# A change to a kernel

A Trainium2 kernel in raw Bass. Each change is traced through the code before it is run; then its result is given, and at the end why.

## The inputs

The reference program's inputs, by name, type and shape:

~~~text
L0_attn_y_all: float32 [2, 2048, 256]
L0_attn_Wq: float32 [256, 256]
L0_attn_bq: float32 [256]
L0_attn_Wk: float32 [256, 256]
L0_attn_bk: float32 [256]
L0_attn_Wv: float32 [256, 256]
L0_attn_bv: float32 [256]
L0_attn_Wo: float32 [256, 256]
L0_attn_bo: float32 [256]
L0_ffn_W_r: float32 [256, 256]
L0_ffn_W_k: float32 [256, 256]
L0_ffn_W_v: float32 [256, 256]
L0_ffn_mu_r: float32 [256]
L0_ffn_mu_k: float32 [256]
~~~

## The kernel

This version passes the check below. Parts that the changes do not touch are left out, as marked.

~~~python
import concourse.bass as bass
from concourse import mybir
from contextlib import ExitStack
def attention_channel_mix_block(nc, y, wq, bq, wk, bk, wv, bv, wo, bo, w_r, w_k, w_v, mu_r, mu_k, out):
    f32, f32r = mybir.dt.float32, mybir.dt.float32r
    ALU, ACT = mybir.AluOpType, mybir.ActivationFunctionType
    B, T, C = y.shape
    P = 128
    KC = C // P
    TG = 4
    GW = TG * P
    GB = T // GW
# ... lines 13 to 18 stand in the diff
    def width(G, c, p):
        return (p + 1) * P if c == G % GB else GW
    y_t = y.rearrange("b (n p) c -> p (b n) c", p=P)
    out_t = out.rearrange("b (n p) c -> p (b n) c", p=P)
    ctx = ExitStack()
    with ctx:
        def sb(name, shape, dt=f32):
            return ctx.enter_context(nc.sbuf_tensor(name, shape, dt))
        def sem(name):
            return ctx.enter_context(nc.semaphore(name))
        x_in = sb("x_in", [P, 2, TG, C])
        xhat = sb("xhat", [P, TG, C])
# ... lines 31 to 37 stand in the diff
        e_row = sb("e_row", [P, T])
        DIAG = [P * (p * (p + 1) // 2) for p in range(TG + 1)]
        e_diag = sb("e_diag", [P, DIAG[TG]])
        e_col = sb("e_col", [P, TG])
        prob = sb("prob", [P, 2, GW])
        pT_hi, pT_lo = sb("pT_hi", [P, 2, GW], f32r), sb("pT_lo", [P, 2, GW], f32r)
        hT = sb("hT", [P, 2, KC, GW + 1])
# ... lines 45 to 50 stand in the diff
        ffn_hi, ffn_lo = sb("ffn_hi", [P, 3, KC, C], f32r), sb("ffn_lo", [P, 3, KC, C], f32r)
        cols = sb("cols", [P, 8, KC])
        BQ, BK, BV, MU_R, MU_K, OM_R, OM_K = range(7)
        smalls = sb("smalls", [P, 8])
        bkq = sb("bkq", [P, KC])
        e_const = sb("e_const", [P, 1])
        b_out = sb("b_out", [P, C])
        ident = sb("ident", [P, P])
        minus_half = sb("minus_half", [P, TG])
        stats = sb("stats", [P, TG, 6])
        mean_var = sb("mean_var", [P, TG, 2])
        var_eps = sb("var_eps", [P, TG])
        rstd = sb("rstd", [P, TG])
        stats2 = sb("stats2", [P, TG, 6])
        mean_var2 = sb("mean_var2", [P, TG, 2])
        var_eps2 = sb("var_eps2", [P, TG])
        rstd2 = sb("rstd2", [P, TG])
        row_max = sb("row_max", [P, 2, TG])
        neg_max = sb("neg_max", [P, TG])
        alpha = sb("alpha", [P, TG])
        row_sum = sb("row_sum", [P, TG])
        part_sum = sb("part_sum", [P, TG])
        inv_sum = sb("inv_sum", [P, TG])
        raw_k, raw_q = h_out[:, 0:2, :], h_out[:, 2:4, :]
        raw_v, raw_o = x1[:, 0:2, :], x1[:, 2:4, :]
        raw_ffn = mix[:, 0:3, :].rearrange("p m (k c) -> p m k c", k=KC)
# ... lines 77 to 101 stand in the diff
        def store(sp, G):
            for i in range(2):
                sp.wait_ge(out_ready, 2 * G + i + 1)
                t = G * TG + 2 * i
                sp.dma_start(out_t[:, t:t + 2, :], h_out[:, 2 * i:2 * i + 2, :]).then_inc(stored, 16)
        @block.sync
        def _(sp):
            sp.dma_start(raw_k, halves(wk)).then_inc(w_loaded, 16)
            sp.dma_start(raw_q, halves(wq)).then_inc(w_loaded, 16)
            sp.dma_start(x_in[:, 0], y_t[:, 0:TG, :]).then_inc(x_loaded[0], 16)
# ... lines 112 to 123 left out
            store(sp, NG - 1)
            sp.wait_ge(stored, 32 * NG)
        @block.gpsimd
        def _(pool):
            g = nc.gpsimd
            g.memset(ident[:], 0.0).then_inc(const_ready, 1)
            g.memset(minus_half[:], -0.5).then_inc(const_ready, 1)
# ... lines 131 to 155 stand in the diff
                    w = (p + 1) * P
# ... lines 157 to 178 stand in the diff
            a = nc.scalar
            with nc.allow_non_contiguous_dma(reason="vectors of 256 numbers, once"):
                for i, vec in enumerate((bq, bk, bv, mu_r, mu_k)):
                    sc.dma_start(cols[:, i, :], vec.rearrange("(k p) -> p k", p=P)).then_inc(col_loaded, 16)
            for i, (dst, src) in enumerate(((wkT, bank_g[0]), (wqT, bank_g[1]), (wvT, bank_s[0]))):
                sc.wait_ge(fold_ready, i + 1)
                a.activation(dst, src[:].rearrange("p (k c) -> p k c", k=KC), ACT.Copy).then_inc(fold_moved, 1)
            def high(dst, src, done, **kw):
                a.activation(dst, src, ACT.Copy, **kw).then_inc(done, 1)
# ... lines 188 to 190 left out
            def kT_part(G, h):
                sc.wait_ge(kT_ready, KC * G + h + 1)
                if G == 0 and h == 0:
                    sc.wait_ge(fold_split, 3)
                g0 = (G % GB) * GW
                a.activation(kT_hi[:, h, g0:g0 + GW], bank_s[h][:], ACT.Identity, bias=bkq[:, h:h + 1]).then_inc(kT_high, 1)
            def v_part(G, t):
                sc.wait_ge(v_ready, TG * G + t + 1)
                high(v_hi[:, (G % GB) * TG + t, :], (bank_p + bank_o)[t][:, 0:C], v_high)
# ... lines 200 to 206 stand in the diff
            high(wkq_hi[:], bank_s[1][:].rearrange("p (k c) -> p k c", k=KC), fold_moved, scale=SCALE)
            sc.wait_ge(fold_ready, 5)
            for h in range(KC):
                high(wvo_hi[:, h, 0:C], (bank_o[0], bank_o[1])[h][:, 0:C], fold_moved)
            sc.wait_ge(fold_ready, 6)
            high(wvo_hi[:, :, C:C + 1], bank_p[0][:, 0:KC].rearrange("p (k a) -> p k a", a=1), fold_moved, scale=SCALE)
            for h in range(KC):
                kT_part(0, h)
# ... lines 215 to 251 stand in the diff
                def mu_part(j):
                    h, mu = j % KC, (MU_K, MU_R)[j // KC]
                    sc.wait_ge(hT_copied, KC * G + h + 1)
                    high(mix[:, j], hT[:, G % 2, h, 1:GW + 1], mu_done, scale=cols[:, mu, h:h + 1])
                def mix_part(j):
                    sc.wait_ge(mixed, 2 * KC * G + j + 1)
                    high(mix_hi[:, j], mix[:, j], mix_high)
# ... lines 259 to 311 stand in the diff
            def kT_part(G, h):
                dve.wait_ge(kT_high, KC * G + h + 1)
                g0 = (G % GB) * GW
                v.scalar_tensor_tensor(kT_lo[:, h, g0:g0 + GW], bank_s[h][:], bkq[:, h:h + 1],
                                       kT_hi[:, h, g0:g0 + GW].bitcast(f32), ALU.add, ALU.subtract).then_inc(kT_split, 1)
            def v_part(G, t):
                dve.wait_ge(v_high, TG * G + t + 1)
                bank, tile = (bank_p + bank_o)[t], (G % GB) * TG + t
                last = v.tensor_scalar(e_col[:, t:t + 1], bank[:, C:C + 1], e_const[:, 0:1], None, ALU.add)
# ... lines 321 to 331 stand in the diff
            for h in range(KC):
                xT_part(0, h)
            dve.wait_ge(fold_moved, 4)
            v.scalar_tensor_tensor(wkq_lo[:], bank_s[1][:].rearrange("p (k c) -> p k c", k=KC), SCALE,
                                   wkq_hi[:].bitcast(f32), ALU.mult, ALU.subtract).then_inc(fold_split, 1)
            dve.wait_ge(fold_moved, 6)
            for h in range(KC):
                last = v.tensor_tensor(wvo_lo[:, h, 0:C], bank_o[h][:, 0:C], wvo_hi[:, h, 0:C].bitcast(f32), ALU.subtract)
            dve.wait_ge(fold_moved, 7)
            v.scalar_tensor_tensor(wvo_lo[:, :, C:C + 1], bank_p[0][:, 0:KC].rearrange("p (k a) -> p k a", a=1), SCALE,
                                   wvo_hi[:, :, C:C + 1].bitcast(f32), ALU.mult, ALU.subtract).then_inc(fold_split, 1)
            v.tensor_scalar(e_const[:], bank_p[0][:, 2 * KC:2 * KC + 1], SCALE, None, ALU.mult)
            v.tensor_scalar(bkq[:], bank_p[0][:, KC:2 * KC], SCALE, None, ALU.mult).then_inc(fold_split, 1)
            dve.wait_ge(fold_ready, 7)
            v.tensor_tensor(b_out[:], bank_p[1][:, 0:C], bo_rows, ALU.add).then_inc(bias_ready, 1)
            for h in range(KC):
# ... lines 348 to 436 stand in the diff
                    v.scalar_tensor_tensor(mix[:, j], hT[:, G % 2, h, 0:GW], cols[:, om, h:h + 1], mix[:, j],
                                           ALU.mult, ALU.add).then_inc(mixed, 1)
# ... lines 439 to 455 stand in the diff
            mm = nc.tensor.matmul
            def product(dst, parts):
                last = None
                for n, (a_hi, a_lo, b_hi, b_lo) in enumerate(parts):
                    end = n == len(parts) - 1
                    mm(dst, a_hi, b_hi, start=n == 0, stop=False)
                    mm(dst, a_hi, b_lo, start=False, stop=False)
                    last = mm(dst, a_lo, b_hi, start=False, stop=end)
                return last
# ... lines 465 to 471 stand in the diff
                    for t in range(TG):
                        last = nc.tensor.transpose(bank_g[h][:, t * P:(t + 1) * P], xhat[:, t, h * P:(h + 1) * P], ident[:])
                    last.then_inc(xT_ready, 1)
            def kT(G):
                pe.wait_ge(xT_split, KC * (G + 1))
                for h in range(KC):
                    project(bank_s[h][:], wkq_hi, wkq_lo, slice(h * P, (h + 1) * P), xT_hi, xT_lo).then_inc(kT_ready, 1)
            def vv(G):
                if G > 0:
                    pe.wait_ge(o_added, FIRST[G])
                for t in range(TG):
                    rows = slice(t * P, (t + 1) * P)
                    product((bank_p + bank_o)[t][:, 0:C + 2],
                            [(xT_hi[:, k, rows], xT_lo[:, k, rows], wvo_hi[:, k, :], wvo_lo[:, k, :]) for k in range(KC)])\
# ... lines 486 to 530 stand in the diff
                for d in range(KC):
                    for k in range(KC):
                        last = nc.tensor.transpose(bank[:, d * C + k * P:d * C + (k + 1) * P], raw[:, k, d * P:(d + 1) * P], ident[:])
                last.then_inc(fold_ready, 1)
            pe.wait_ge(fold_moved, 3)
            xT(0)
            for h in range(KC):
                for d in range(KC):
                    last = mm(bank_s[1][:, h * C:(h + 1) * C], wkT[:, d, h * P:(h + 1) * P], wqT[:, d, :], start=d == 0, stop=d == KC - 1)
# ... lines 540 to 545 left out
            for dst, left, vec in ((0, wkT, BQ), (KC, wqT, BK)):
                for h in range(KC):
                    for d in range(KC):
                        last = mm(bank_p[0][:, dst + h:dst + h + 1], left[:, d, h * P:(h + 1) * P], cols[:, vec, d:d + 1],
                                  start=d == 0, stop=d == KC - 1)
            for d in range(KC):
                last = mm(bank_p[0][:, 2 * KC:2 * KC + 1], cols[:, BK, d:d + 1].to_broadcast([P, P]), cols[:, BQ, d:d + 1],
                          start=d == 0, stop=d == KC - 1)
            last.then_inc(fold_ready, 1)
            for d in range(KC):
                last = mm(bank_p[1][:, 0:C], cols[:, BV, d:d + 1].to_broadcast([P, P]), raw_o[:, d, :], start=d == 0, stop=d == KC - 1)
            last.then_inc(fold_ready, 1)
            pe.wait_ge(fold_split, 1)
            kT(0)
            pe.wait_ge(fold_split, 3)
# ... lines 561 to 570 stand in the diff
                                                   raw_ffn[:, i, d, k * P:(k + 1) * P], ident[:])
# ... lines 572 to 622 stand in the diff
_INS = ["L0_attn_y_all", "L0_attn_Wq", "L0_attn_bq", "L0_attn_Wk", "L0_attn_bk", "L0_attn_Wv", "L0_attn_bv", "L0_attn_Wo",
        "L0_attn_bo", "L0_ffn_W_r", "L0_ffn_W_k", "L0_ffn_W_v", "L0_ffn_mu_r", "L0_ffn_mu_k"]
def kernel(**inputs):
# ... lines 626 to 640 left out
~~~

## The check

Each version is built for the chip and then run in the instruction-level simulator with its race detector on. The run must end, and the outputs must be finite and agree with the reference within bounds. A version can fail by a data race, a semaphore race, a deadlock, NaN or inf, wrong values, a read of memory that it has not written, or a refusal by the build. The simulator fills memory that was never written with NaN and refuses most reads of bytes that still belong to an earlier tile.

## Change 1, to the kernel above

~~~diff
--- before.py
+++ after.py
@@ -13,6 +13,7 @@
     NG = B * GB
     SCALE = float(C) ** -0.5
     MASKED = -3.0e38
+    FFN_SCALE = (1.0, 1.0, 0.5)
     EPS = 1e-5
     STEPS = [[(c, p) for c in range(g + 1) for p in range(TG)] for g in (G % GB for G in range(NG))]
     FIRST = [sum(len(s) for s in STEPS[:G]) for G in range(NG + 1)]
@@ -31,7 +32,7 @@
         o_sum = sb("o_sum", [P, TG, C])
         x1 = sb("x1", [P, TG, C])
         h_out = sb("h_out", [P, TG, C])
-        sig = sb("sig", [P, TG, C])
+        gate = sb("gate", [P, TG, C])
         xT_hi, xT_lo = sb("xT_hi", [P, KC, GW], f32r), sb("xT_lo", [P, KC, GW], f32r)
         kT_hi, kT_lo = sb("kT_hi", [P, KC, T], f32r), sb("kT_lo", [P, KC, T], f32r)
         v_hi, v_lo = sb("v_hi", [P, T // P, C], f32r), sb("v_lo", [P, T // P, C], f32r)
@@ -45,6 +46,7 @@
         mix = sb("mix", [P, 2 * KC, GW])
         mix_hi, mix_lo = sb("mix_hi", [P, 2 * KC, GW], f32r), sb("mix_lo", [P, 2 * KC, GW], f32r)
         act = sb("act", [P, KC, GW])
+        relu = sb("relu", [P, GW])
         act_hi, act_lo = sb("act_hi", [P, KC, GW], f32r), sb("act_lo", [P, KC, GW], f32r)
         wkq_hi, wkq_lo = sb("wkq_hi", [P, KC, C], f32r), sb("wkq_lo", [P, KC, C], f32r)
         wvo_hi, wvo_lo = sb("wvo_hi", [P, KC, C + 2], f32r), sb("wvo_lo", [P, KC, C + 2], f32r)
@@ -77,25 +79,25 @@
         wkT = act[:, 0, :].rearrange("p (k c) -> p k c", k=KC)
         wqT = act[:, 1, :].rearrange("p (k c) -> p k c", k=KC)
         wvT = prob[:, 1, :].rearrange("p (k c) -> p k c", k=KC)
-        bo_rows = sig[:, 0, :]
+        bo_rows = gate[:, 0, :]
         bank_s, bank_p, bank_o, bank_g = [
             [ctx.enter_context(nc.psum_tensor(f"{n}{i}", [P, GW], f32)) for i in range(2)] for n in ("S", "PT", "O", "G")]
-        ffn_bank = (bank_g[1], bank_s[0], bank_s[1])
+        ffn_bank = (bank_g[0], bank_g[1], bank_g[0])
         x_loaded = [sem(f"x_loaded{i}") for i in range(2)]
         (w_loaded, col_loaded, ffn_loaded, stored, const_ready, fold_ready, fold_moved, fold_split,
          bias_ready, ffn_ready, ffn_high, ffn_split, om_ready, stat1, var1_ready, eps1_ready, rstd1_ready, xhat_ready, xb_ready,
          xT_ready, xT_high, xT_split, kT_ready, kT_high, kT_split, v_ready, v_high, v_split, ecol_ready,
          e_ready, e_copied, mask_ready, s_ready, s_used, nmax_ready, exp_done, alpha_done, pT_ready, pT_high,
          pT_split, sum_done, inv_ready, o_ready, o_added, x1_ready, stat2, var2_ready, eps2_ready, rstd2_ready,
-         h_ready, hT_ready, hT_copied, prev_ready, mu_done, mixed, mix_high, mix_split, k_ready, k_relu,
-         squared, act_high, act_split, r_ready, r_exp, sig_plus, sig_ready, ff_ready, ff_used, out_ready) = [sem(n) for n in (
+         h_ready, hT_ready, hT_copied, prev_ready, mu_done, mixed, mix_high, xk_split, xr_split, k_ready, k_relu,
+         squared, act_high, act_split, r_ready, gate_ready, ff_ready, ff_used, out_ready) = [sem(n) for n in (
             "w_loaded col_loaded ffn_loaded stored const_ready fold_ready fold_moved fold_split "
             "bias_ready ffn_ready ffn_high ffn_split om_ready stat1 var1_ready eps1_ready rstd1_ready xhat_ready xb_ready "
             "xT_ready xT_high xT_split kT_ready kT_high kT_split v_ready v_high v_split ecol_ready "
             "e_ready e_copied mask_ready s_ready s_used nmax_ready exp_done alpha_done pT_ready pT_high "
             "pT_split sum_done inv_ready o_ready o_added x1_ready stat2 var2_ready eps2_ready rstd2_ready "
-            "h_ready hT_ready hT_copied prev_ready mu_done mixed mix_high mix_split k_ready k_relu "
-            "squared act_high act_split r_ready r_exp sig_plus sig_ready ff_ready ff_used out_ready").split()]
+            "h_ready hT_ready hT_copied prev_ready mu_done mixed mix_high xk_split xr_split k_ready k_relu "
+            "squared act_high act_split r_ready gate_ready ff_ready ff_used out_ready").split()]
         block = ctx.enter_context(nc.Block())
         def halves(w):
             return w.rearrange("(k p) c -> p k c", p=P)
@@ -131,25 +133,29 @@
             pool.wait_ge(const_ready, 2)
             g.affine_select(out=ident[:], in_=ident[:], compare_op=ALU.not_equal, fill=1.0, base=0,
                             pattern=[[-1, P]], channel_multiplier=1).then_inc(const_ready, 1)
-            def rsqrt(mv, ve, rs, ready, eps_done, done, G):
-                pool.wait_ge(ready, G + 1)
-                g.tensor_scalar(ve[:], mv[:, :, 1], EPS, None, ALU.add).then_inc(eps_done, 1)
-                pool.wait_ge(eps_done, G + 1)
-                g.tensor_tensor(rs[:], ve[:], minus_half[:], ALU.pow).then_inc(done, 1)
+            def rsqrt(mv, ve, rs, ready, eps_done, done, count, tiles):
+                pool.wait_ge(ready, count)
+                g.tensor_scalar(ve[:, tiles], mv[:, tiles, 1], EPS, None, ALU.add).then_inc(eps_done, 1)
+                pool.wait_ge(eps_done, count)
+                g.tensor_tensor(rs[:, tiles], ve[:, tiles], minus_half[:, tiles], ALU.pow).then_inc(done, 1)
+            def rsqrt1(G):
+                rsqrt(mean_var, var_eps, rstd, var1_ready, eps1_ready, rstd1_ready, G + 1, slice(0, TG))
+            def rsqrt2(G, p):
+                rsqrt(mean_var2, var_eps2, rstd2, var2_ready, eps2_ready, rstd2_ready, TG * G + p + 1, slice(p, p + 1))
             def add_bias(G):
-                pool.wait_ge(xhat_ready, G + 1)
+                pool.wait_ge(xhat_ready, TG * (G + 1))
                 pool.wait_ge(bias_ready, 1)
                 for t in range(TG):
                     last = g.tensor_tensor(x_in[:, G % 2, t, :], x_in[:, G % 2, t, :], b_out[:], ALU.add)
                 last.then_inc(xb_ready, 1)
-            rsqrt(mean_var, var_eps, rstd, var1_ready, eps1_ready, rstd1_ready, 0)
+            rsqrt1(0)
             add_bias(0)
             def add_and_release(G):
                 for i in range(2):
                     pool.wait_ge(ff_used, 2 * G + i + 1)
                     s = slice(2 * i, 2 * i + 2)
                     g.tensor_tensor(h_out[:, s, :], h_out[:, s, :], x1[:, s, :], ALU.add).then_inc(out_ready, 1)
-            for G in range(NG):
+            def masks(G):
                 pool.wait_ge(e_copied, G + 1)
                 e0 = (G % GB) * GW
                 for p in range(TG):
@@ -157,22 +163,22 @@
                     g.affine_select(out=e_diag[:, DIAG[p]:DIAG[p] + w], in_=e_row[:, e0:e0 + w],
                                     compare_op=ALU.is_ge, fill=MASKED, base=p * P,
                                     pattern=[[-1, w]], channel_multiplier=1).then_inc(mask_ready, 1)
+            masks(0)
+            for G in range(NG):
                 if G > 0:
                     add_and_release(G - 1)
                 if G + 1 < NG:
-                    rsqrt(mean_var, var_eps, rstd, var1_ready, eps1_ready, rstd1_ready, G + 1)
+                    rsqrt1(G + 1)
                     add_bias(G + 1)
-                rsqrt(mean_var2, var_eps2, rstd2, var2_ready, eps2_ready, rstd2_ready, G)
-                for j in range(2 * KC):
+                for p in range(TG):
+                    rsqrt2(G, p)
+                if G + 1 < NG:
+                    masks(G + 1)
+                for h in range(KC):
+                    j = KC + h
                     pool.wait_ge(mix_high, 2 * KC * G + j + 1)
                     g.tensor_tensor(mix_lo[:, j], mix[:, j], mix_hi[:, j].bitcast(f32), ALU.subtract)\
-                        .then_inc(mix_split, 1)
-                for h in range(KC):
-                    pool.wait_ge(act_high, KC * G + h + 1)
-                    g.tensor_tensor(act[:, h], act[:, h], act[:, h], ALU.mult).then_inc(squared, 1)
-                    pool.wait_ge(squared, KC * G + h + 1)
-                    g.tensor_tensor(act_lo[:, h], act[:, h], act_hi[:, h].bitcast(f32), ALU.subtract)\
-                        .then_inc(act_split, 1)
+                        .then_inc(xr_split, 1)
             add_and_release(NG - 1)
         @block.scalar
         def _(sc):
@@ -200,7 +206,21 @@
             def e_part(G):
                 sc.wait_ge(e_ready, G + 1)
                 g0 = (G % GB) * GW
-                high(e_row[:, g0:g0 + GW], bank_g[0][:], e_copied)
+                high(e_row[:, g0:g0 + GW], bank_p[0][:], e_copied)
+            def exps(G, i):
+                c, p = STEPS[G][i]
+                w, s = width(G, c, p), FIRST[G] + i
+                sc.wait_ge(nmax_ready, s + 1)
+                acc = row_sum if c == 0 else part_sum
+                a.activation(prob[:, s % 2, 0:w], prob[:, s % 2, 0:w], ACT.Exp, bias=neg_max[:, p:p + 1],
+                             accum_out=acc[:, p:p + 1]).then_inc(exp_done, 1)
+                if c > 0:
+                    a.activation(alpha[:, p:p + 1], row_max[:, (c - 1) % 2, p:p + 1], ACT.Exp,
+                                 bias=neg_max[:, p:p + 1])
+            def pT_part(G, i):
+                w, s = width(G, *STEPS[G][i]), FIRST[G] + i
+                sc.wait_ge(pT_ready, s + 1)
+                high(pT_hi[:, s % 2, 0:w], bank_p[s % 2][:, 0:w], pT_high)
             for h in range(KC):
                 xT_part(0, h)
             sc.wait_ge(fold_ready, 4)
@@ -215,37 +235,27 @@
             for t in range(TG):
                 v_part(0, t)
             e_part(0)
+            exps(0, 0)
+            exps(0, 1)
             for i in range(3):
                 sc.wait_ge(ffn_ready, i + 1)
-                high(ffn_hi[:, i], ffn_bank[i][:].rearrange("p (k c) -> p k c", k=KC), ffn_high)
+                high(ffn_hi[:, i], ffn_bank[i][:].rearrange("p (k c) -> p k c", k=KC), ffn_high, scale=FFN_SCALE[i])
             for G in range(NG):
-                steps, base = STEPS[G], FIRST[G]
-                n = len(steps)
+                n = len(STEPS[G])
                 for i in range(n + 1):
-                    if i < n:
-                        c, p = steps[i]
-                        w = width(G, c, p)
-                        s = base + i
-                        sc.wait_ge(nmax_ready, s + 1)
-                        acc = row_sum if c == 0 else part_sum
-                        a.activation(prob[:, s % 2, 0:w], prob[:, s % 2, 0:w], ACT.Exp, bias=neg_max[:, p:p + 1],
-                                     accum_out=acc[:, p:p + 1]).then_inc(exp_done, 1)
-                        if c > 0:
-                            a.activation(alpha[:, p:p + 1], row_max[:, (c - 1) % 2, p:p + 1], ACT.Exp,
-                                         bias=neg_max[:, p:p + 1])
                     if i == n and G + 1 < NG:
                         xT_part(G + 1, 0)
                     if i >= 1:
-                        c, p = steps[i - 1]
-                        w = width(G, c, p)
-                        s = base + i - 1
-                        sc.wait_ge(pT_ready, s + 1)
-                        high(pT_hi[:, s % 2, 0:w], bank_p[s % 2][:, 0:w], pT_high)
+                        pT_part(G, i - 1)
                     if i == n and G + 1 < NG:
                         xT_part(G + 1, 1)
+                    if 2 <= i < n:
+                        exps(G, i)
                 if G + 1 < NG:
                     for h in range(KC):
                         kT_part(G + 1, h)
+                    for t in range(TG):
+                        v_part(G + 1, t)
                 for h in range(KC):
                     sc.wait_ge(hT_ready, KC * G + h + 1)
                     high(hT[:, G % 2, h, 1:GW + 1], bank_g[h][:], hT_copied)
@@ -259,53 +269,54 @@
                 mu_part(0)
                 mu_part(1)
                 if G + 1 < NG:
-                    v_part(G + 1, 0)
-                    v_part(G + 1, 1)
+                    e_part(G + 1)
                 mix_part(0)
                 mix_part(1)
-                if G + 1 < NG:
-                    v_part(G + 1, 2)
-                    v_part(G + 1, 3)
                 mu_part(2)
                 mu_part(3)
                 if G + 1 < NG:
-                    e_part(G + 1)
+                    exps(G + 1, 0)
                 mix_part(2)
+                if G + 1 < NG:
+                    exps(G + 1, 1)
                 mix_part(3)
                 for h in range(KC):
                     sc.wait_ge(k_ready, KC * G + h + 1)
-                    a.activation(act[:, h], bank_s[h][:], ACT.Relu).then_inc(k_relu, 1)
+                    a.activation(relu[:], bank_g[h][:], ACT.Relu).then_inc(k_relu, 1)
                     sc.wait_ge(k_relu, KC * G + h + 1)
-                    a.activation(act_hi[:, h], act[:, h], ACT.Square).then_inc(act_high, 1)
+                    a.activation(act[:, h], relu[:], ACT.Square).then_inc(squared, 1)
+                    sc.wait_ge(squared, KC * G + h + 1)
+                    high(act_hi[:, h], act[:, h], act_high)
                 for i in range(2):
                     sc.wait_ge(r_ready, 2 * G + i + 1)
-                    a.activation(sig[:, 2 * i:2 * i + 2, :], bank_g[i][:].rearrange("p (t c) -> p t c", c=C),
-                                 ACT.Exp, scale=-1.0).then_inc(r_exp, 1)
+                    a.activation(gate[:, 2 * i:2 * i + 2, :], bank_o[i][:].rearrange("p (t c) -> p t c", c=C),
+                                 ACT.Tanh, scale=0.5).then_inc(gate_ready, 1)
         @block.vector
         def _(dve):
             v = nc.vector
             def low(dst, src, hi, done):
                 v.tensor_tensor(dst, src, hi.bitcast(f32), ALU.subtract).then_inc(done, 1)
-            def norm_stats(src, st, mv, t):
-                v.bn_stats(st[:, t, :], src).then_inc(stat1 if st is stats else stat2, 1)
-            def aggregate(st, mv, stat, done, G):
-                dve.wait_ge(stat, TG * (G + 1))
+            def ln1_stats(G, t):
+                if t == 0:
+                    dve.wait_ge(x_loaded[G % 2], 16 * (G // 2 + 1))
+                v.bn_stats(stats[:, t, :], x_in[:, G % 2, t, :]).then_inc(stat1, 1)
+            def ln1_variance(G):
+                dve.wait_ge(stat1, TG * (G + 1))
                 for t in range(TG):
-                    last = v.bn_aggr(mv[:, t, :], st[:, t, :])
-                last.then_inc(done, 1)
-            def ln1(G, part):
-                if part == 0:
-                    dve.wait_ge(x_loaded[G % 2], 16 * (G // 2 + 1))
-                    for t in range(TG):
-                        v.bn_stats(stats[:, t, :], x_in[:, G % 2, t, :]).then_inc(stat1, 1)
-                if part == 1:
-                    aggregate(stats, mean_var, stat1, var1_ready, G)
-                if part == 2:
+                    last = v.bn_aggr(mean_var[:, t, :], stats[:, t, :])
+                last.then_inc(var1_ready, 1)
+            def ln1_apply(G, t):
+                if t == 0:
                     dve.wait_ge(rstd1_ready, G + 1)
-                    for t in range(TG):
-                        last = v.tensor_scalar(xhat[:, t, :], x_in[:, G % 2, t, :], mean_var[:, t, 0:1],
-                                               rstd[:, t:t + 1], ALU.subtract, ALU.mult)
-                    last.then_inc(xhat_ready, 1)
+                v.tensor_scalar(xhat[:, t, :], x_in[:, G % 2, t, :], mean_var[:, t, 0:1], rstd[:, t:t + 1],
+                                ALU.subtract, ALU.mult).then_inc(xhat_ready, 1)
+            def ln1_plan(n):
+                if n == TG:
+                    return {0: [(ln1_stats, 0), (ln1_stats, 1)], 1: [(ln1_stats, 2), (ln1_stats, 3), (ln1_variance,)],
+                            2: [(ln1_apply, 0), (ln1_apply, 1)], 3: [(ln1_apply, 2), (ln1_apply, 3)]}
+                plan = {t: [(ln1_stats, t)] for t in range(TG)}
+                plan[TG - 1] += [(ln1_variance,)]
+                return plan | {TG + t: [(ln1_apply, t)] for t in range(TG)}
             def xT_part(G, h):
                 dve.wait_ge(xT_high, KC * G + h + 1)
                 low(xT_lo[:, h], bank_g[h][:], xT_hi[:, h], xT_split)
@@ -321,11 +332,13 @@
                 if t == TG - 1:
                     last.then_inc(ecol_ready, 1)
                 low(v_lo[:, tile, :], bank[:, 0:C], v_hi[:, tile, :], v_split)
-            ln1(0, 0)
-            ln1(0, 1)
+            for t in range(TG):
+                ln1_stats(0, t)
+            ln1_variance(0)
             v.memset(wvo_hi[:, :, C:C + 2].bitcast(f32), 0.0).then_inc(om_ready, 1)
             v.memset(wvo_lo[:, :, C:C + 2].bitcast(f32), 0.0).then_inc(om_ready, 1)
-            ln1(0, 2)
+            for t in range(TG):
+                ln1_apply(0, t)
             dve.wait_ge(col_loaded, 80)
             v.tensor_scalar(cols[:, OM_R:OM_K + 1, :], cols[:, MU_R:MU_K + 1, :], -1.0, 1.0, ALU.mult, ALU.add)\
                 .then_inc(om_ready, 1)
@@ -348,89 +361,103 @@
                 kT_part(0, h)
             for t in range(TG):
                 v_part(0, t)
-            for i in range(3):
-                dve.wait_ge(ffn_high, i + 1)
-                low(ffn_lo[:, i], ffn_bank[i][:].rearrange("p (k c) -> p k c", k=KC), ffn_hi[:, i], ffn_split)
+            def scores(G, i):
+                c, p = STEPS[G][i]
+                w, s = width(G, c, p), FIRST[G] + i
+                if c == G % GB:
+                    dve.wait_ge(mask_ready, TG * G + p + 1)
+                    e_s = e_diag[:, DIAG[p]:DIAG[p] + w]
+                else:
+                    e_s = e_row[:, c * GW:c * GW + w]
+                dve.wait_ge(s_ready, s + 1)
+                before = MASKED if c == 0 else row_max[:, (c - 1) % 2, p:p + 1]
+                v.tensor_tensor_reduce(out=prob[:, s % 2, 0:w], in0=bank_s[s % 2][:, 0:w], in1=e_s, scale=1.0,
+                                       scalar=before, op0=ALU.add, op1=ALU.max,
+                                       accum_out=row_max[:, c % 2, p:p + 1]).then_inc(s_used, 1)
+                dve.wait_ge(s_used, s + 1)
+                v.tensor_scalar(neg_max[:, p:p + 1], row_max[:, c % 2, p:p + 1], -1.0, None, ALU.mult)\
+                    .then_inc(nmax_ready, 1)
+            def pT_part(G, i):
+                c, p = STEPS[G][i]
+                w, s = width(G, c, p), FIRST[G] + i
+                dve.wait_ge(pT_high, s + 1)
+                low(pT_lo[:, s % 2, 0:w], bank_p[s % 2][:, 0:w], pT_hi[:, s % 2, 0:w], pT_split)
+                if c > 0:
+                    v.scalar_tensor_tensor(row_sum[:, p:p + 1], row_sum[:, p:p + 1], alpha[:, p:p + 1],
+                                           part_sum[:, p:p + 1], ALU.mult, ALU.add).then_inc(sum_done, 1)
+            def o_part(G, i):
+                c, p = STEPS[G][i]
+                s = FIRST[G] + i
+                o = bank_o[s % 2][:, 0:C]
+                dve.wait_ge(o_ready, s + 1)
+                if c == 0:
+                    v.tensor_copy(o_sum[:, p, :], o).then_inc(o_added, 1)
+                else:
+                    v.scalar_tensor_tensor(o_sum[:, p, :], o_sum[:, p, :], alpha[:, p:p + 1], o,
+                                           ALU.mult, ALU.add).then_inc(o_added, 1)
+                if c == G % GB:
+                    v.reciprocal(inv_sum[:, p:p + 1], row_sum[:, p:p + 1]).then_inc(inv_ready, 1)
+                    dve.wait_ge(inv_ready, TG * G + p + 1)
+                    dve.wait_ge(o_added, s + 1)
+                    if p == 0:
+                        dve.wait_ge(xb_ready, G + 1)
+                        if G > 0:
+                            dve.wait_ge(out_ready, 2 * G)
+                    v.scalar_tensor_tensor(x1[:, p, :], o_sum[:, p, :], inv_sum[:, p:p + 1],
+                                           x_in[:, G % 2, p, :], ALU.mult, ALU.add).then_inc(x1_ready, 1)
+                    dve.wait_ge(x1_ready, TG * G + p + 1)
+                    v.bn_stats(stats2[:, p, :], x1[:, p, :]).then_inc(stat2, 1)
+                    dve.wait_ge(stat2, TG * G + p + 1)
+                    v.bn_aggr(mean_var2[:, p, :], stats2[:, p, :]).then_inc(var2_ready, 1)
+            def h_part(G, p):
+                dve.wait_ge(rstd2_ready, TG * G + p + 1)
+                if G > 0 and p == 0:
+                    dve.wait_ge(stored, 32 * G)
+                v.tensor_scalar(h_out[:, p, :], x1[:, p, :], mean_var2[:, p, 0:1], rstd2[:, p:p + 1],
+                                ALU.subtract, ALU.mult).then_inc(h_ready, 1)
             def out_part(G):
                 for i in range(2):
                     dve.wait_ge(ff_ready, 2 * G + i + 1)
-                    dve.wait_ge(sig_ready, 2 * G + i + 1)
-                    v.tensor_tensor(h_out[:, 2 * i:2 * i + 2, :], bank_g[i][:].rearrange("p (t c) -> p t c", c=C),
-                                    sig[:, 2 * i:2 * i + 2, :], ALU.mult).then_inc(ff_used, 1)
+                    v.scalar_tensor_tensor(h_out[:, 2 * i:2 * i + 2, :].rearrange("p t c -> p (t c)"),
+                                           gate[:, 2 * i:2 * i + 2, :].rearrange("p t c -> p (t c)"), 1.0, bank_g[i][:],
+                                           ALU.add, ALU.mult).then_inc(ff_used, 1)
+            scores(0, 0)
+            scores(0, 1)
+            for i in range(3):
+                dve.wait_ge(ffn_high, i + 1)
+                v.scalar_tensor_tensor(ffn_lo[:, i], ffn_bank[i][:].rearrange("p (k c) -> p k c", k=KC), FFN_SCALE[i],
+                                       ffn_hi[:, i].bitcast(f32), ALU.mult, ALU.subtract).then_inc(ffn_split, 1)
             for G in range(NG):
-                steps, base = STEPS[G], FIRST[G]
-                n = len(steps)
-                g = G % GB
+                n, g = len(STEPS[G]), G % GB
+                plan = ln1_plan(n) if G + 1 < NG else {}
                 for i in range(n + 2):
-                    if i < n:
-                        c, p = steps[i]
-                        w, s = width(G, c, p), base + i
-                        if c == g:
-                            dve.wait_ge(mask_ready, TG * G + p + 1)
-                            e_s = e_diag[:, DIAG[p]:DIAG[p] + w]
-                        else:
-                            e_s = e_row[:, c * GW:c * GW + w]
-                        dve.wait_ge(s_ready, s + 1)
-                        before = MASKED if c == 0 else row_max[:, (c - 1) % 2, p:p + 1]
-                        v.tensor_tensor_reduce(out=prob[:, s % 2, 0:w], in0=bank_s[s % 2][:, 0:w], in1=e_s, scale=1.0,
-                                               scalar=before, op0=ALU.add, op1=ALU.max,
-                                               accum_out=row_max[:, c % 2, p:p + 1]).then_inc(s_used, 1)
-                        dve.wait_ge(s_used, s + 1)
-                        v.tensor_scalar(neg_max[:, p:p + 1], row_max[:, c % 2, p:p + 1], -1.0, None, ALU.mult)\
-                            .then_inc(nmax_ready, 1)
-                    if i == 0 and G > 0:
-                        out_part(G - 1)
+                    if 2 <= i < n:
+                        scores(G, i)
                     if i == n and G + 1 < NG:
                         xT_part(G + 1, 0)
                     if 1 <= i <= n:
-                        c, p = steps[i - 1]
-                        w, s = width(G, c, p), base + i - 1
-                        dve.wait_ge(pT_high, s + 1)
-                        low(pT_lo[:, s % 2, 0:w], bank_p[s % 2][:, 0:w], pT_hi[:, s % 2, 0:w], pT_split)
-                        if c > 0:
-                            v.scalar_tensor_tensor(row_sum[:, p:p + 1], row_sum[:, p:p + 1], alpha[:, p:p + 1],
-                                                   part_sum[:, p:p + 1], ALU.mult, ALU.add).then_inc(sum_done, 1)
+                        pT_part(G, i - 1)
+                    for what, *args_ in plan.get(i, ()):
+                        what(G + 1, *args_)
+                    if i == 1 and G > 0:
+                        out_part(G - 1)
                     if i == n and G + 1 < NG:
                         xT_part(G + 1, 1)
                     if i >= 2:
-                        c, p = steps[i - 2]
-                        s = base + i - 2
-                        o = bank_o[s % 2][:, 0:C]
-                        dve.wait_ge(o_ready, s + 1)
-                        if c == 0:
-                            v.tensor_copy(o_sum[:, p, :], o).then_inc(o_added, 1)
-                        else:
-                            v.scalar_tensor_tensor(o_sum[:, p, :], o_sum[:, p, :], alpha[:, p:p + 1], o,
-                                                   ALU.mult, ALU.add).then_inc(o_added, 1)
-                        if c == g:
-                            v.reciprocal(inv_sum[:, p:p + 1], row_sum[:, p:p + 1]).then_inc(inv_ready, 1)
-                            dve.wait_ge(inv_ready, TG * G + p + 1)
-                            dve.wait_ge(o_added, s + 1)
-                            if p == 0:
-                                dve.wait_ge(xb_ready, G + 1)
-                                if G > 0:
-                                    dve.wait_ge(out_ready, 2 * G)
-                            v.scalar_tensor_tensor(x1[:, p, :], o_sum[:, p, :], inv_sum[:, p:p + 1],
-                                                   x_in[:, G % 2, p, :], ALU.mult, ALU.add).then_inc(x1_ready, 1)
-                            dve.wait_ge(x1_ready, TG * G + p + 1)
-                            v.bn_stats(stats2[:, p, :], x1[:, p, :]).then_inc(stat2, 1)
-                    if G + 1 < NG and 1 <= i <= 3:
-                        ln1(G + 1, i - 1)
-                aggregate(stats2, mean_var2, stat2, var2_ready, G)
+                        o_part(G, i - 2)
+                    if i >= n - 1:
+                        h_part(G, i - (n - 1))
                 if g == 0:
                     v.memset(hT[:, G % 2, :, 0:1], 0.0).then_inc(prev_ready, 1)
                 else:
                     v.tensor_copy(hT[:, G % 2, :, 0:1], hT[:, (G - 1) % 2, :, GW:GW + 1]).then_inc(prev_ready, 1)
-                dve.wait_ge(rstd2_ready, G + 1)
-                if G > 0:
-                    dve.wait_ge(stored, 32 * G)
-                for t in range(TG):
-                    last = v.tensor_scalar(h_out[:, t, :], x1[:, t, :], mean_var2[:, t, 0:1], rstd2[:, t:t + 1],
-                                           ALU.subtract, ALU.mult)
-                last.then_inc(h_ready, 1)
-                if G + 1 < NG:
-                    for h in range(KC):
-                        kT_part(G + 1, h)
+                if G + 1 < NG:
+                    kT_part(G + 1, 0)
+                h_part(G, TG - 1)
+                if G + 1 < NG:
+                    kT_part(G + 1, 1)
+                    for t in range(TG):
+                        v_part(G + 1, t)
                 def mix_part(j):
                     h, om = j % KC, (OM_K, OM_R)[j // KC]
                     dve.wait_ge(mu_done, 2 * KC * G + j + 1)
@@ -439,17 +466,18 @@
                 dve.wait_ge(prev_ready, G + 1)
                 mix_part(0)
                 mix_part(1)
-                if G + 1 < NG:
-                    for t in range(TG):
-                        v_part(G + 1, t)
+                for h in range(KC):
+                    dve.wait_ge(mix_high, 2 * KC * G + h + 1)
+                    low(mix_lo[:, h], mix[:, h], mix_hi[:, h], xk_split)
+                if G + 1 < NG:
+                    scores(G + 1, 0)
                 mix_part(2)
+                if G + 1 < NG:
+                    scores(G + 1, 1)
                 mix_part(3)
-                for i in range(2):
-                    dve.wait_ge(r_exp, 2 * G + i + 1)
-                    s = sig[:, 2 * i:2 * i + 2, :]
-                    v.tensor_scalar(s, s, 1.0, None, ALU.add).then_inc(sig_plus, 1)
-                    dve.wait_ge(sig_plus, 2 * G + i + 1)
-                    v.reciprocal(s, s).then_inc(sig_ready, 1)
+                for h in range(KC):
+                    dve.wait_ge(act_high, KC * G + h + 1)
+                    low(act_lo[:, h], act[:, h], act_hi[:, h], act_split)
             out_part(NG - 1)
         @block.tensor
         def _(pe):
@@ -465,7 +493,7 @@
             def project(dst, w_hi, w_lo, cols_, x_hi, x_lo):
                 return product(dst, [(w_hi[:, k, cols_], w_lo[:, k, cols_], x_hi[:, k, :], x_lo[:, k, :]) for k in range(KC)])
             def xT(G):
-                pe.wait_ge(xhat_ready, G + 1)
+                pe.wait_ge(xhat_ready, TG * (G + 1))
                 if G >= 2:
                     pe.wait_ge(ff_used, 2 * (G - 1))
                 for h in range(KC):
@@ -486,45 +514,67 @@
                         .then_inc(v_ready, 1)
             def e(G):
                 pe.wait_ge(ecol_ready, G + 1)
-                if G > 0:
-                    pe.wait_ge(hT_copied, KC * G)
+                pe.wait_ge(v_split, TG * (G + 1))
                 for t in range(TG):
-                    last = nc.tensor.transpose(bank_g[0][:, t * P:(t + 1) * P], e_col[:, t:t + 1].to_broadcast([P, P]), ident[:])
+                    last = nc.tensor.transpose(bank_p[0][:, t * P:(t + 1) * P], e_col[:, t:t + 1].to_broadcast([P, P]), ident[:])
                 last.then_inc(e_ready, 1)
             def hTr(G):
-                pe.wait_ge(h_ready, G + 1)
+                pe.wait_ge(h_ready, TG * (G + 1))
                 for h in range(KC):
                     for t in range(TG):
                         last = nc.tensor.transpose(bank_g[h][:, t * P:(t + 1) * P], h_out[:, t, h * P:(h + 1) * P], ident[:])
                     last.then_inc(hT_ready, 1)
             def kk(G):
-                pe.wait_ge(mix_split, 2 * KC * G + KC)
-                if G + 1 < NG:
-                    pe.wait_ge(kT_split, KC * (G + 2))
-                for h in range(KC):
-                    project(bank_s[h][:], ffn_hi[:, 0], ffn_lo[:, 0], slice(h * P, (h + 1) * P),
+                pe.wait_ge(xk_split, KC * (G + 1))
+                for h in range(KC):
+                    project(bank_g[h][:], ffn_hi[:, 0], ffn_lo[:, 0], slice(h * P, (h + 1) * P),
                             mix_hi[:, 0:KC], mix_lo[:, 0:KC]).then_inc(k_ready, 1)
-            def rr(G):
-                pe.wait_ge(mix_split, 2 * KC * (G + 1))
-                if G + 1 < NG:
-                    pe.wait_ge(e_copied, G + 2)
+            def by_rows(banks, x_hi, x_lo, w_hi, w_lo, done):
                 for i in range(2):
                     for t in range(2 * i, 2 * i + 2):
                         rows = slice(t * P, (t + 1) * P)
-                        last = product(bank_g[i][:, (t % 2) * C:(t % 2 + 1) * C],
-                                       [(mix_hi[:, KC + k, rows], mix_lo[:, KC + k, rows], ffn_hi[:, 1, k, :], ffn_lo[:, 1, k, :])
-                                        for k in range(KC)])
-                    last.then_inc(r_ready, 1)
+                        last = product(banks[i][:, (t % 2) * C:(t % 2 + 1) * C],
+                                       [(x_hi[:, k, rows], x_lo[:, k, rows], w_hi[:, k, :], w_lo[:, k, :]) for k in range(KC)])
+                    last.then_inc(done, 1)
+            def rr(G):
+                pe.wait_ge(xr_split, KC * (G + 1))
+                if G + 1 == NG:
+                    pe.wait_ge(o_added, FIRST[NG])
+                by_rows(bank_o, mix_hi[:, KC:], mix_lo[:, KC:], ffn_hi[:, 1], ffn_lo[:, 1], r_ready)
             def ff(G):
                 pe.wait_ge(act_split, KC * (G + 1))
-                pe.wait_ge(r_exp, 2 * (G + 1))
-                for i in range(2):
-                    for t in range(2 * i, 2 * i + 2):
-                        rows = slice(t * P, (t + 1) * P)
-                        last = product(bank_g[i][:, (t % 2) * C:(t % 2 + 1) * C],
-                                       [(act_hi[:, k, rows], act_lo[:, k, rows], ffn_hi[:, 2, k, :], ffn_lo[:, 2, k, :])
-                                        for k in range(KC)])
-                    last.then_inc(ff_ready, 1)
+                by_rows(bank_g, act_hi, act_lo, ffn_hi[:, 2], ffn_lo[:, 2], ff_ready)
+            def scores(G, i):
+                c, p = STEPS[G][i]
+                s, rows = FIRST[G] + i, slice(p * P, (p + 1) * P)
+                keys = slice(c * GW, c * GW + max(width(G, c, p), 2 * P))
+                if i >= 2:
+                    pe.wait_ge(s_used, s - 1)
+                else:
+                    pe.wait_ge(kT_split, KC * (G + 1))
+                product(bank_s[s % 2][:, 0:keys.stop - keys.start],
+                        [(xT_hi[:, k, rows], xT_lo[:, k, rows], kT_hi[:, k, keys], kT_lo[:, k, keys]) for k in range(KC)])\
+                    .then_inc(s_ready, 1)
+            def pT(G, i):
+                s = FIRST[G] + i
+                pe.wait_ge(exp_done, s + 1)
+                if i == 0:
+                    pe.wait_ge(e_copied, G + 1)
+                for b in range(width(G, *STEPS[G][i]) // P):
+                    last = nc.tensor.transpose(bank_p[s % 2][:, b * P:(b + 1) * P], prob[:, s % 2, b * P:(b + 1) * P], ident[:])
+                last.then_inc(pT_ready, 1)
+            def pv(G, i):
+                c, p = STEPS[G][i]
+                s = FIRST[G] + i
+                pe.wait_ge(pT_split, s + 1)
+                if i >= 2:
+                    pe.wait_ge(o_added, s - 1)
+                elif G > 0:
+                    pe.wait_ge(gate_ready, 2 * G)
+                product(bank_o[s % 2][:, 0:C],
+                        [(pT_hi[:, s % 2, b * P:(b + 1) * P], pT_lo[:, s % 2, b * P:(b + 1) * P],
+                          v_hi[:, c * TG + b, :], v_lo[:, c * TG + b, :]) for b in range(width(G, c, p) // P)])\
+                    .then_inc(o_ready, 1)
             pe.wait_ge(const_ready, 3)
             for i, (raw, bank, need) in enumerate(((raw_k, bank_g[0], 32), (raw_q, bank_g[1], 32), (raw_v, bank_s[0], 80))):
                 pe.wait_ge(w_loaded, need if i else 80)
@@ -561,10 +611,12 @@
             pe.wait_ge(bias_ready, 1)
             vv(0)
             e(0)
+            scores(0, 0)
+            scores(0, 1)
             pe.wait_ge(ffn_loaded, 48)
             for i in range(3):
-                if i == 1:
-                    pe.wait_ge(kT_split, KC)
+                if i == 2:
+                    pe.wait_ge(ffn_split, 1)
                 for k in range(KC):
                     for d in range(KC):
                         last = nc.tensor.transpose(ffn_bank[i][:, k * C + d * P:k * C + (d + 1) * P],
@@ -572,51 +624,26 @@
                 last.then_inc(ffn_ready, 1)
             pe.wait_ge(ffn_split, 3)
             for G in range(NG):
-                steps, base = STEPS[G], FIRST[G]
-                n, g = len(steps), G % GB
-                pe.wait_ge(kT_split, KC * (G + 1))
-                if G > 0:
-                    pe.wait_ge(k_relu, KC * G)
+                n = len(STEPS[G])
                 for i in range(n + 2):
-                    if i < n:
-                        c, p = steps[i]
-                        s, rows = base + i, slice(p * P, (p + 1) * P)
-                        w = max(width(G, c, p), 2 * P)
-                        keys = slice(c * GW, c * GW + w)
-                        if i >= 2:
-                            pe.wait_ge(s_used, s - 1)
-                        product(bank_s[s % 2][:, 0:w],
-                                [(xT_hi[:, k, rows], xT_lo[:, k, rows], kT_hi[:, k, keys], kT_lo[:, k, keys]) for k in range(KC)])\
-                            .then_inc(s_ready, 1)
-                    if i == 0 and G > 0:
-                        ff(G - 1)
+                    if 2 <= i < n:
+                        scores(G, i)
                     if i == n and G + 1 < NG:
                         xT(G + 1)
                     if 1 <= i <= n:
-                        c, p = steps[i - 1]
-                        s = base + i - 1
-                        pe.wait_ge(exp_done, s + 1)
-                        if i == 1:
-                            pe.wait_ge(v_split, TG * (G + 1))
-                        for b in range(width(G, c, p) // P):
-                            last = nc.tensor.transpose(bank_p[s % 2][:, b * P:(b + 1) * P], prob[:, s % 2, b * P:(b + 1) * P], ident[:])
-                        last.then_inc(pT_ready, 1)
+                        pT(G, i - 1)
+                    if i == 1 and G > 0:
+                        ff(G - 1)
                     if i >= 2:
-                        c, p = steps[i - 2]
-                        s = base + i - 2
-                        pe.wait_ge(pT_split, s + 1)
-                        if i >= 4:
-                            pe.wait_ge(o_added, s - 1)
-                        product(bank_o[s % 2][:, 0:C],
-                                [(pT_hi[:, s % 2, b * P:(b + 1) * P], pT_lo[:, s % 2, b * P:(b + 1) * P],
-                                  v_hi[:, c * TG + b, :], v_lo[:, c * TG + b, :]) for b in range(width(G, c, p) // P)])\
-                            .then_inc(o_ready, 1)
+                        pv(G, i - 2)
                 if G + 1 < NG:
                     kT(G + 1)
+                    vv(G + 1)
                 hTr(G)
                 if G + 1 < NG:
-                    vv(G + 1)
                     e(G + 1)
+                    scores(G + 1, 0)
+                    scores(G + 1, 1)
                 kk(G)
                 rr(G)
             ff(NG - 1)
~~~

### Trace

Step 1, the diff in order.
- FFN_SCALE is added; `sig` becomes `gate`; `relu` [P, GW] is new; `ffn_bank` becomes (G0, G1, G0).
- Semaphores: `mix_split` becomes `xk_split` and `xr_split`. `r_exp`, `sig_plus`, `sig_ready` go and `gate_ready` comes.
- Pool: rsqrt1 per group, rsqrt2 per tile, `masks` moved ahead, mix_lo only for j = 2, 3.
- Scalar: e_part reads `bank_p[0]`; exps and pT_part become helpers; exps(G+1, 0/1) move into group G's tail; relu, square and high copy; Tanh into `gate`.
- Vector: ln1 spread over steps, scores/pT/o/h parts, out_part at i == 1, mix_lo j = 0, 1 and act_lo.
- Tensor: e in `bank_p[0]`, kk in `bank_g`, rr in `bank_o`, scores(G+1, 0/1) before kk, vv before hTr.

Step 2, ffn weight banks. Trip i = 2 rewrites `bank_g[0]`, which trip 0 filled. `pe.wait_ge(ffn_split, 1)` follows the Vector subtraction, which itself waited on `ffn_high` 1. Both readers are done.

Step 3, LN1 in a group with n = 4. Trip 0 takes stats 0, 1; trip 1 stats 2, 3 and the variance; trips 2 and 3 apply. `ln1_apply` at t = 0 waits `rstd1_ready` G+2. Pool reaches rsqrt1(G+1) after add_and_release(G-1), which needs ff_used 2G from out_part at i == 1. Vector issues that before trip 2, so there is no cycle. xhat_ready now rises 4 per group, and both printed readers use `TG * (G + 1)`.
The x load of G+1 is now awaited before out_part(G-1). Its order against store(G-1) on the sync queue stands in the omitted lines, so it is not judged.

Step 4, LN2. o_part(G, n-4) runs at i = n-2 and produces var2_ready 4G+1. h_part(G, 0) runs at i = n-1. Pool must first clear add_bias(G+1), which needs xhat_ready 4(G+2). The last apply is at i = 3 for n = 4 and i = 7 for n = 8, placed before h_part in that same trip. The single-column slices are [P, 1] on all operands. `stored` 32*G guards h_out at p == 0.

Step 5, the S banks. kT(G+1) overwrites them after xT_split 2(G+2), which Vector issues at i = n, after scores(G, n-1). scores(G+1, 0) waits `kT_split` 2(G+2), after both kT readers. kk no longer uses them.

Step 6, the P and O banks. vv(G+1) waits `o_added` FIRST[G+1], and the earlier pv steps waited on every pT_split. e(G+1) waits v_split 4(G+2), then writes `bank_p[0]`. pT(G+1, 0) waits e_copied G+2. rr(G) writes O after that same v_split wait, or after o_added FIRST[NG] for the last group. pv(G+1, 0) waits gate_ready 2(G+1), so Tanh has read O first. This holds.

Step 7, the G banks. kk(G) waits xk_split 2(G+1); that chain goes through mix_high, mixed, mu_done and hT_copied for both halves. ff(G) waits act_split, behind act_high and hence behind both k_relu reads. xT(G+1) waits ff_used 2G, which drains ff(G-1). hTr(G) follows xT_split through kT(G+1).

Step 8, masks and early scores. masks(G+1) waits e_copied G+2, reached through ecol_ready, later on Vector than every scores(G). Thus e_diag is free. Scalar's exps(G+1, 0) needs nmax_ready, then s_ready and, only where its c = 0 equals (G+1) % GB, mask_ready; Pool runs masks(G+1) before its mix_lo work. Scalar's e_part(G+1) stands before exps(G+1, 0). Nothing circles back.

Step 9, relu and act. One relu buffer serves h = 0 and 1. `sc.wait_ge(squared, ...)` is passed before the second Relu, so the reader has finished. The size grows by 2 KiB. The value 0.5*W_v times (tanh(r/2) + 1) equals the sigmoid gate times W_v, so the algebra agrees.

Step 10, the removed waits around the gate. Before, out_part had `dve.wait_ge(sig_ready, 2 * G + i + 1)` and ff had `pe.wait_ge(r_exp, ...)`. After, out_part waits only `ff_ready`, and ff waits only `act_split`. Does anything else order the Tanh write to `gate` before Vector reads it?
For G-1 inside the loop: out_part(G-1) at i == 1 follows pT_part(G, 0), which waits pT_high FIRST[G]+1. Scalar issues that copy after both Tanh instructions of group G-1, and the ScalarE queue is a strict FIFO by the Trainium skill's tensor engine page. That increment fires on completion of a later ScalarE instruction, so the middle groups are covered.

Step 11, the last group. `out_part(NG - 1)` stands after the loop and no pT_part of a later group precedes it. Vector's last Scalar wait is `act_high` KC*NG, met by the `high(act_hi[:, h], ...)` issued before the Tanh loop. It then waits ff_ready 2(NG-1)+1. Tensor runs kk(NG-1), rr(NG-1), then ff(NG-1), gated by act_split only. rr increments r_ready; Scalar then starts Tanh, while Tensor starts ff at once if act_split is in.
gate_ready reaches 2NG at the end, but its only waiter is `pe.wait_ge(gate_ready, 2 * G)` in pv, at most 2(NG-1). So no chain leads from the last two Tanh writes to the Vector reads of gate[:, 0:2] and gate[:, 2:4]. The Trainium skill's architecture page says engines are ordered only by semaphores. Timing would often let Tanh finish during the ff matmuls, but that is no ordering.

Step 12, whether bytes could be unwritten: `gate` holds older values from earlier groups, so a stale read would be finite. Banks do not conflict here: Tanh reads O, ff writes G.

Step 13, weighing. All other moved accesses close. The last group's gate write on ScalarE and read on VectorE are unordered on every schedule, a fault the race detector should report as a data race. The unseen sync-queue order remains a lesser risk of a hang.

Verdict before the run: it fails with a data race (chance of passing: 6 in 100).

### Result

The version failed with a data race.

~~~text
RaceCondition: Single-core race (core 0)
READ(gate) without proper synchronization with prior op WRITE(gate) which is Activation instruction #438, but this READ is only synchronized with Activation instructions through #437.
Prior Instruction I-1315 : ACT Activation wait:S[r_ready]>=15 out=[dt.float32@gate_set:[[1024, 128], [1, 512]]] in=[dt.float32@O0_set:[[512, 128], [1, 512]], 0, 0.5, 0] func=ActivationFunctionType.Tanh  update:S[gate_ready]++1
Current Instruction I-2856 : DVE TensorScalarPtr wait:S[ff_ready]>=15 out=[dt.float32@h_out_set:[[1024, 128], [1, 512]]] in=[dt.float32@gate_set:[[1024, 128], [1, 512]], 1, dt.float32@G0_set:[[512, 128], [1, 512]]] op0=AluOpType.add reverse0=False op1=AluOpType.mult reverse1=False apply_transpose=False is_tensor_scalar_addr=False is_scalar_tensor_tensor=True is_tensor_tensor_scan=False negate_second_output=False  update:S[ff_used]++1
~~~

## Trying a fix

Step 11 found it: `r_ready` >= 15 and `ff_ready` >= 15 are `2 * G + i + 1` for the last group's first half, G = 7, i = 0. Tanh is #438, past the #437 bound. `out_part` must wait for each half's `gate_ready`; a wait there also covers i = 1.

~~~diff
--- before.py
+++ after.py
@@ -419,4 +419,5 @@
                 for i in range(2):
                     dve.wait_ge(ff_ready, 2 * G + i + 1)
+                    dve.wait_ge(gate_ready, 2 * G + i + 1)
                     v.scalar_tensor_tensor(h_out[:, 2 * i:2 * i + 2, :].rearrange("p t c -> p (t c)"),
                                            gate[:, 2 * i:2 * i + 2, :].rearrange("p t c -> p (t c)"), 1.0, bank_g[i][:],
~~~

Each Tanh increments `gate_ready` once, so count 2 * G + i + 1 covers exactly the half being read. Tanh needs only `r_ready`, whose chain does not pass through `out_part` of the same group, so no cycle arises. In earlier groups the preceding `pT_high` wait already implies the count. No space is added. The remaining risk is a second fault hidden behind this one, perhaps in the unseen sync lines; a pass is likely. Chance of passing: 91 in 100.

The patched version passed the check.

The run confirms that the one added wait ends the reported race and that no second fault or hang lay behind it in the simulator; the patched version was not run on a chip. The patch cures the fault: each half waits for its own Tanh and no more. In the earlier groups the wait adds no order, since `pT_high` already gave it. No part of the change is lost.

## Why change 1 failed

The deciding rule is from the Trainium skill's architecture page: engines run in parallel and synchronize only through semaphores.

Before the change, Vector's own `dve.wait_ge(r_exp, 2 * G + i + 1)` ordered it after Scalar's write, and `dve.wait_ge(sig_ready, 2 * G + i + 1)` held the multiply.

On a chip the multiply could therefore take stale, finite gate values (not run); whether the time of the `ff` matmuls would hide it was not measured.

The trace in hindsight. The right cause was reached, and steps 10 and 11 decided it: the removed waits, then the last group, where no later Scalar increment covers the read. Step 10's claim that middle groups are covered fits the reported pair, which lies in the last group; the patched version waits in every group, so its run does not test that claim alone. Step 3 left the sync-queue order open because its lines are omitted; the patched version passed, so no hang lay there in the simulator. Step 7 orders `hTr(G)` through `kT(G+1)`, which the last group does not have; there the `h_ready` wait gives the order, since `h_part` needs `rstd2_ready`, which Pool gives only after its `ff_used` waits in `add_and_release(NG - 2)`. Step 11's remark that Tanh would often finish during the `ff` matmuls is a timing guess and was not measured.

To carry over. When a change drops intermediate semaphores between a producer and a consumer engine, trace the order again for every trip, the last one included: there the next trip's waits no longer cover the read. Where no waiter reaches the final count of the new completion semaphore, check that another ordered path covers the last read.
